# A change to a kernel

A Trainium2 kernel in raw Bass. Each change is traced through the code before it is run; then its result is given, and at the end why.

## The inputs

From the reference program:

~~~python
kernel_name = 'mk_gnn_preln_d1_gnn_r64_586c95'
~~~

The reference program's inputs, by name, type and shape:

~~~text
x: float32 [100000, 160]
src: int32 [25000]
dst: int32 [25000]
edge_attr_3: float32 [25000, 3]
edge_attr_64: float32 [25000, 64]
L0_gnn_W_skip0: float32 [64, 96]
L0_gnn_W_skip1: float32 [32, 32]
L0_gnn_W_nl0: float32 [64, 64]
L0_gnn_W_nl1: float32 [32, 32]
L0_gnn_W_fc1: float32 [64, 64]
L0_gnn_W_fc2: float32 [64, 224]
L0_gnn_W_out_s: float32 [96, 96]
L0_gnn_W_out_v: float32 [128, 32]
~~~

## The kernel

This version passes the check below. Parts that the changes do not touch are left out, as marked.

~~~python
from contextlib import ExitStack
import concourse.bass as bass
from concourse import mybir
ALU = mybir.AluOpType
ACT = mybir.ActivationFunctionType
F32 = mybir.dt.float32
F16 = mybir.dt.float16
BF16 = mybir.dt.bfloat16
I32 = mybir.dt.int32
AX_X = mybir.AxisListType.X
P = 128
EPS = 1e-5
def gnn_layer(nc, x, src, dst, edge_vec, edge_feat_t, w_skip0, w_skip1, w_nl0, w_nl1,
              w_fc1, w_fc2, w_out_s, w_out_v, out):
    N, F = x.shape
    S = w_skip0.shape[0]
    V = w_skip1.shape[0]
    SG = w_skip0.shape[1]
    W = w_fc2.shape[1]
    Z = SG + 3 * V
    assert (S, V, F, SG, W) == (64, 32, 160, 96, 224)
    ET, NT = src.shape
    GE = 4
    NG = NT // GE
    EF = w_fc1.shape[0]
    assert NT % GE == 0
    G = 8
    MN = P * G
    NM = -(-N // MN)
    LAST_P = (N - (NM - 1) * MN) // G
    assert N % G == 0
    BPM = G // 2
    NB = NM * BPM
    CAP = P // 2
    BR, BLOCK, BATCH = 20, 10, 5
    W_EVEN, W_ODD, SHARE, ROUND = 2.0 ** 4, 2.0 ** -12, 2.0 ** 16, 1.5 * 2.0 ** 23
    assert NT % BR == 0 and BR == 2 * BLOCK and BLOCK * ET < 2048 and ET * NT < 2 ** 15
    MW = 200
    LOCAL, NODE = Z, Z + 1
    TU = SG + 6 * V
    TS = 256
    messages = nc.dram_tensor("messages", (1 + ET * NT, MW), F32).ap()
    with ExitStack() as ctx:
        def sb(name, shape, dt=F32):
            return ctx.enter_context(nc.sbuf_tensor(name, shape, dt))
        def sem(name):
            return ctx.enter_context(nc.semaphore(name))
        ident = sb("ident", [P, P])
        tri_before = sb("tri_before", [ET, ET], F16)
        tri_rest = sb("tri_rest", [ET, ET], F16)
# ... lines 51 to 89 left out
        most_i = sb("most_i", [ET, 1], I32)
        wsk_a = sb("wsk_a", [P, SG + 2 * V])
        wsk_z = sb("wsk_z", [P, 4 * V])
        wnl_a = sb("wnl_a", [P, S + 2 * V])
        wnl_z = sb("wnl_z", [P, 4 * V])
        wfc1 = sb("wfc1", [2 * EF, 2 * EF])
        wfc2 = sb("wfc2", [2 * EF, W])
        wo_s = sb("wo_s", [S + V, SG])
        wo_v = sb("wo_v", [P, 2 * V])
        wo_u = sb("wo_u", [P, 2 * V])
# ... lines 100 to 102 left out
        both = sb("both", [ET, 2, BATCH])
# ... lines 104 to 108 left out
        D = 4
# ... lines 110 to 113 left out
        U, XU = 4, 8
        LV = 16
        SEED = 1597463007.0
        xb = sb("xb", [P, XU, G, F])
        n_stat = sb("n_stat", [P, 2, U * G, 6])
        n_sum = sb("n_sum", [P, 2, 5, U * G])
        n_seed = sb("n_seed", [P, 2, U * G], I32)
        n_step = sb("n_step", [P, 2, 2, U * G])
        n_rstd = sb("n_rstd", [P, 2, U * G])
        n_bias = sb("n_bias", [P, 2, U * G])
        nn = sb("nn", [P, 2, 2, F, 4])
        with ExitStack() as msg_ctx:
            def sb_msg(name, shape, dt=F32):
                return msg_ctx.enter_context(nc.sbuf_tensor(name, shape, dt))
            dst_g = sb_msg("dst_g", [P, D, GE], I32)
            xg = sb_msg("xg", [P, D, GE, F])
            ef = sb_msg("ef", [2 * EF, 2, 2 * ET])
            e_stat = sb_msg("e_stat", [ET, D, GE, 6])
            e_sum = sb_msg("e_sum", [ET, D, 5, GE])
            e_rstd = sb_msg("e_rstd", [ET, D, GE])
            e_bias = sb_msg("e_bias", [ET, D, GE])
            hn = sb_msg("hn", [ET, 2, F, GE])
            ht = sb_msg("ht", [P, 2, GE * ET])
            hz = sb_msg("hz", [P, 2, ET])
            hid = sb_msg("hid", [2 * EF, 2 * ET])
            w_sb = sb_msg("w_sb", [ET, 2, GE, W])
            tp = sb_msg("tp", [ET, 2, GE, 2 * TU])
            xvh = sb_msg("xvh", [ET, GE, 3, V])
            dot = sb_msg("dot", [ET, 2, GE, V])
            w4xv = sb_msg("w4xv", [ET, GE, 3, V])
            cr_a = sb_msg("cr_a", [ET, GE, 3, V])
            cr_b = sb_msg("cr_b", [ET, GE, 3, V])
            tpt = sb_msg("tpt", [P, 2, 3 * ET])
        RC = 10
        NC = NT // RC
        CREDIT = 2 * RC
        again = sb("again", [ET, 2, RC, MW])
        rel = sb("rel", [ET, 2, RC])
        macro_base = sb("macro_base", [ET, 1])
        iota_key = sb("iota_key", [ET, MN])
        key_hot = sb("key_hot", [ET, 2, MN])
        slot_m = sb("slot_m", [P, U, BPM], I32)
        mg = sb("mg", [P, U, BPM, MW])
        hot = sb("hot", [P, 2, BPM, P])
        nt_a = sb("nt_a", [P, 2, 4 * P])
        nt_z = sb("nt_z", [P, 2, P])
        sg = sb("sg", [P, 2, 4, V])
        ob = sb("ob", [P, U, G, F])
        s_in = sem("s_in")
        s_pad = sem("s_pad")
        s_w = sem("s_w")
        s_clr = sem("s_clr")
        s_const = sem("s_const")
        s_gp_steps = sem("s_gp_steps")
        s_dve_steps = sem("s_dve_steps")
        s_tab = sem("s_tab")
        s_sqrt = sem("s_sqrt")
        s_wready = sem("s_wready")
        s_row0 = sem("s_row0")
        s_held = sem("s_held")
        b_hot = sem("b_hot")
        b_pre = sem("b_pre")
        b_rank = sem("b_rank")
        b_off = sem("b_off")
        b_slot = sem("b_slot")
        b_split = sem("b_split")
        b_share = sem("b_share")
        b_dec = sem("b_dec")
        b_empty = sem("b_empty")
        b_const = sem("b_const")
        b_tab = sem("b_tab")
        b_rows_sb = sem("b_rows_sb")
        b_most = sem("b_most")
        b_fin = sem("b_fin")
        b_free = sem("b_free")
        b_last = sem("b_last")
        b_table = sem("b_table")
        e_idx = sem("e_idx")
        e_x = [sem(f"e_x{b}") for b in range(D)]
        e_f = [sem("e_f0"), sem("e_f1")]
        e_dot = sem("e_dot")
        e_cross = sem("e_cross")
        e_hu = sem("e_hu")
        e_fix = sem("e_fix")
        e_sums = sem("e_sums")
        e_var = sem("e_var")
        e_pw = sem("e_pw")
        e_ln = sem("e_ln")
        e_norm = sem("e_norm")
        e_t = sem("e_t")
        e_ht = sem("e_ht")
        e_h1 = sem("e_h1")
        e_hid = sem("e_hid")
        e_w = sem("e_w")
        e_wsb = sem("e_wsb")
        e_xs = sem("e_xs")
        e_px = sem("e_px")
        e_w4xv = sem("e_w4xv")
        e_gp = sem("e_gp")
        e_tp = sem("e_tp")
        e_tt = sem("e_tt")
        e_ttsb = sem("e_ttsb")
        e_m = sem("e_m")
        e_msb = sem("e_msb")
        e_st = [sem("e_st0"), sem("e_st1")]
        class Nodes:
            def __init__(self, name):
                self.x = [sem(f"{name}_x{u}") for u in range(XU)]
                self.idx = sem(f"{name}_idx")
                self.g = [sem(f"{name}_g{u}") for u in range(U)]
                self.root = sem(f"{name}_root")
                self.ln = sem(f"{name}_ln")
                self.norm = sem(f"{name}_norm")
                self.norm_d = sem(f"{name}_norm_d")
                self.t = sem(f"{name}_t")
                self.ht = sem(f"{name}_ht")
                self.hot = sem(f"{name}_hot")
                self.z = sem(f"{name}_z")
                self.sg = sem(f"{name}_sg")
                self.fs = sem(f"{name}_fs")
                self.mul = sem(f"{name}_mul")
                self.res = sem(f"{name}_res")
                self.st = [sem(f"{name}_st{u}") for u in range(U)]
        FIRST, SECOND, OPEN, ROUNDS = "first", "second", "open", "rounds"
        main = Nodes("n")
        redo = Nodes("r")
        r_iota = sem("r_iota")
        r_key = sem("r_key")
        r_m = [sem("r_m0"), sem("r_m1")]
        r_rel = sem("r_rel")
        r_base = sem("r_base")
        r_used = sem("r_used")
        weight_loads = [(wfc2[0:EF, :], w_fc2), (wfc2[EF:2 * EF, :], w_fc2)]
        for j in range(2):
            part = slice(EF * j, EF * j + EF)
            weight_loads.append((wfc1[part, part], w_fc1))
        weight_loads += [(wo_s[:, :], w_out_s), (wo_u[S:2 * S, V:2 * V], w_out_v[0:S, :]),
                         (wo_u[0:2 * V, 0:V], w_out_v[S:S + 2 * V, :]),
                         (wsk_a[0:S, 0:SG], w_skip0), (wnl_a[0:S, 0:S], w_nl0)]
        for j in range(2):
            weight_loads.append((wo_v[2 * V * j:2 * V * j + 2 * V, V * j:V * j + V], w_out_v[S:S + 2 * V, :]))
            rows = slice(S + V * j, S + V * j + V)
            weight_loads += [(wsk_a[rows, SG + V * j:SG + V * j + V], w_skip1),
                             (wnl_a[rows, S + V * j:S + V * j + V], w_nl1)]
        for j in range(4):
            cols = slice(V * j, V * j + V)
            weight_loads += [(wsk_z[j:P:4, cols], w_skip1), (wnl_z[j:P:4, cols], w_nl1)]
        def wait(eng, s, value):
            if not (isinstance(value, int) and value <= 0):
                eng.wait_ge(s, value)
        def earlier(q, b, depth, per):
            return q // depth * per if isinstance(q, int) else (q - b) * (per // depth)
        def edge_tiles(eng, body):
            def round_b(q):
                for k in range(BR):
                    body(q * BR + k, k, q)
            round_b(0)
            with eng.Fori(1, NT // BR - 1) as q:
                round_b(q)
            round_b(NT // BR - 1)
        def tile_exists(t):
            return not isinstance(t, int) or 0 <= t < NT
        def groups(eng, body):
            loops = (NG - 3 - D) // D
            for q in range(D):
                body(q, q % D)
            with eng.Fori(0, loops) as r:
                for b in range(D):
                    body(D * r + (D + b), b)
            for q in range(D * (loops + 1), NG + 3):
                body(q, q % D)
        def within(q):
            return not isinstance(q, int) or 0 <= q < NG
        def chunks(eng, body):
            with eng.Fori(0, NC // 2) as r:
                body(2 * r, 0)
                body(2 * r + 1, 1)
        def macros(eng, body):
            full = (NM - 4 - XU) // XU
            for i in range(XU):
                body(i, i % XU)
            with eng.Fori(0, full) as r:
                for u in range(XU):
                    body(XU * r + (XU + u), u)
            for i in range(XU + XU * full, NM):
                body(i, i % XU)
        def macro_exists(i):
            return not isinstance(i, int) or 0 <= i < NM
        with ExitStack() as psum_ctx:
            def ps(name, shape, dt=F32):
                return psum_ctx.enter_context(nc.psum_tensor(name, shape, dt))
            bank = [ps(f"bank{i}", [P, 1024]) for i in range(4)]
            p_cnt = [bank[0][0:ET, 512 * j:512 * j + NB] for j in range(2)]
            p_tab = [bank[1][:, 0:NB], bank[2][:, 0:NB]]
            p_t = bank[0][:, 0:GE * ET]
            p_h = p_t[:, 0:2 * ET]
            p_tz = bank[0][:, 512:512 + ET]
            p_w = bank[1][0:ET, :].rearrange("p (t c) -> p t c", c=TS)[:, :, 0:W]
            p_x = bank[2][0:ET, :].rearrange("p (t c) -> p t c", c=TS)[:, :, 0:F]
            p_xs = p_x[:, :, 0:S]
            p_xv = p_x[:, :, S:F].rearrange("p t (i k) -> p t i k", i=3)
            p_m = bank[3][0:ET, 0:2 * (V + Z)].rearrange("p (t c) -> p t c", c=V + Z)
            p_tt = bank[3][:, 512:512 + 3 * ET]
            q_t = [bank[0][:, 0:512], bank[0][:, 512:1024]]
            q_tz = [bank[1][:, 0:P], bank[1][:, 512:512 + P]]
            q_z = [bank[2 + h][:, :].rearrange("p (t c) -> p t c", c=TS) for h in range(2)]
            block = psum_ctx.enter_context(nc.Block())
            @block.sync
            def _(sp):
                sp.dma_start(src_i[:], src).then_inc(s_in, 16)
                sp.dma_start(vec[:], edge_vec).then_inc(s_in, 16)
                sp.wait_ge(s_pad, 1)
                sp.dma_start(dst_i[0:ET, :], dst).then_inc(s_in, 16)
                sp.wait_ge(s_clr, 1)
                for to, of in weight_loads:
                    sp.dma_start(to, of).then_inc(s_w, 16)
                sp.dma_start(messages[0:1, :], row0[:, :]).then_inc(s_row0, 16)
                def store_msgs(p, b):
                    sp.wait_ge(e_fix, p + 1)
                    rows = messages[bass.ds(p * (GE * ET) + 1, GE * ET), :]
                    sp.dma_start(rows.rearrange("(t p) c -> p t c", p=ET), msg[:, b, :, 0:MW]).then_inc(e_st[b], 16)
                def load_f(q, c):
                    wait(sp, e_h1, q - 1)
                    sp.dma_start(ef[:, c, :], edge_feat_t[bass.ds(q * (2 * EF), 2 * EF), :]).then_inc(e_f[c], 16)
                load_f(0, 0)
                def round_e(q, b):
                    if within(q + 1):
                        load_f(q + 1, 1 - b % 2)
                    if within(q - 3):
                        store_msgs(q - 3, 1 - b % 2)
                def nodes(n, every, parts=(FIRST, SECOND, OPEN, ROUNDS)):
                    def load_x(i, u):
                        rows = x[bass.ds(i * MN, MN), :].rearrange("(p g) f -> p g f", g=G)
                        sp.dma_start(xb[:, u, :, :], rows).then_inc(n.x[u], 16)
                    def load_last(u):
                        rows = x[(NM - 1) * MN:N, :].rearrange("(p g) f -> p g f", g=G)
                        sp.dma_start(xb[0:LAST_P, u, :, :], rows).then_inc(n.x[u], 16)
                    def store_o(i, u):
                        sp.wait_ge(n.res, i + 1)
                        if isinstance(i, int) and i == NM - 1:
                            rows = out[(NM - 1) * MN:N, :].rearrange("(p g) f -> p g f", g=G)
                            sp.dma_start(rows, ob[0:LAST_P, u % U, :, :]).then_inc(n.st[u % U], 16)
                        else:
                            rows = out[bass.ds(i * MN, MN), :].rearrange("(p g) f -> p g f", g=G)
                            sp.dma_start(rows, ob[:, u % U, :, :]).then_inc(n.st[u % U], 16)
                    if OPEN in parts:
                        for i in range(XU):
                            load_x(i, i)
                    if ROUNDS not in parts:
                        return
                    def round_n(i, u):
                        if macro_exists(i - 1):
# ... lines 366 to 368 left out
                        elif macro_exists(i + 7) and macro_exists(i - 1):
                            load_x(i + 7, (u + 7) % XU)
                        if every:
                            def chunk(k, b):
                                sp.wait_ge(r_used, RC * (i * NC + k - 1) + CREDIT)
                                rows = messages[bass.ds(k * (RC * ET) + 1, RC * ET), :]
                                sp.dma_start(again[:, b, :, :], rows.rearrange("(t p) c -> p t c", p=ET)
                                             ).then_inc(r_m[b], 16)
# ... lines 377 to 379 left out
                    for u in range(U):
                        sp.wait_ge(n.st[u], 16 * len(range(u, NM, U)))
                nodes(main, False, (OPEN,))
                groups(sp, round_e)
                nodes(main, False, (ROUNDS,))
                sp.wait_ge(b_fin, 1)
                with sp.If(sp.value_load(most_i[0:1, 0:1]) > CAP):
                    nodes(redo, True)
            @block.gpsimd
            def _(pool):
                pool.memset(dst_i[:], 0).then_inc(s_pad, 1)
                pool.memset(neg_half[:], -0.5).then_inc(s_const, 1)
                pool.memset(ident[:], 0.0).then_inc(s_gp_steps, 1)
                pool.memset(tri_before[:], 0.0).then_inc(s_gp_steps, 1)
                pool.memset(tri_rest[:], 0.0).then_inc(s_gp_steps, 1)
# ... lines 395 to 397 left out
                pool.wait_ge(s_gp_steps, 3)
                pool.affine_select(out=ident[:], in_=ident[:], compare_op=ALU.not_equal, fill=1.0, base=0,
                                   pattern=[[-1, P]], channel_multiplier=1).then_inc(s_const, 1)
                pool.affine_select(out=tri_before[:], in_=tri_before[:], compare_op=ALU.is_ge, fill=1.0, base=0,
# ... lines 402 to 404 left out
                def gathers(q, b):
                    wait(pool, e_norm, q - D + 1)
                    pool.wait_ge(e_idx, q + 1)
                    pool.sem_inc(s_held, 1)
                    for t in range(GE):
                        pool.indirect_dma_start(xg[:, b, t, :], None, x[:, :],
                                                bass.IndirectOffsetOnAxis(ap=dst_g[:, b, t:t + 1], axis=0)
                                                ).then_inc(e_x[b], 16)
                def scales(q, b):
                    pool.wait_ge(e_var, q + 1)
                    pool.tensor_tensor(e_rstd[:, b, :], e_sum[:, b, 4, :], neg_half[0:ET, 0:GE], ALU.pow).then_inc(e_pw, 1)
# ... lines 416 to 450 left out
                def round_e(q, b):
# ... lines 452 to 455 left out
                    if within(q - 1):
# ... lines 457 to 462 left out
                        pool.tensor_tensor(cr_a[:, :, 2, :], w4xv[:, :, 0, :],
                                           h[:, :, 1:2].to_broadcast((ET, GE, V)), ALU.mult).then_inc(e_gp, 1)
                def nodes(n, every):
                    def fetch(i, u):
                        m = u % U
                        wait(pool, n.z, 2 * (i - U) + 2)
                        pool.wait_ge(n.idx, i + 1)
                        pool.sem_inc(s_held, 1)
                        for k in range(BPM):
                            pool.indirect_dma_start(mg[:, m, k, :], None, messages[:, :],
                                                    bass.IndirectOffsetOnAxis(ap=slot_m[:, m, k:k + 1], axis=0)
                                                    ).then_inc(n.g[m], 16)
                    if not every:
                        fetch(0, 0)
                        fetch(1, 1)
                    def round_n(i, u):
                        if macro_exists(i + 2) and not every:
                            fetch(i + 2, (u + 2) % XU)
                    macros(pool, round_n)
# ... lines 482 to 485 left out
                pool.wait_ge(e_st[1], 16 * (NG // 2))
                nodes(main, False)
                pool.wait_ge(b_fin, 1)
                with pool.If(pool.value_load(most_i[0:1, 0:1]) > CAP):
                    pool.iota(iota_i[:], pattern=[[1, 4], [G, P]], base=0, channel_multiplier=0).then_inc(r_iota, 1)
                    nodes(redo, True)
            @block.vector
            def _(dve):
                steps = [0]
                def link(ins):
                    steps[0] += 1
                    ins.then_inc(s_dve_steps, 1)
                    dve.wait_ge(s_dve_steps, steps[0])
                for t in (wfc1, wo_v, wo_u, wsk_a, wsk_z, wnl_a, wnl_z, row0, zeros_w):
                    last = dve.memset(t[:], 0.0)
                link(last)
# ... lines 502 to 506 left out
                def rows_of(q, b):
                    wait(dve, e_x[b], earlier(q, b, D, 64))
                    dve.tensor_copy(dst_g[:, b, :], dst_i[:, bass.ds(q * GE, GE)]).then_inc(e_idx, 1)
# ... lines 510 to 537 left out
                def shift(bias, sums, rstd):
                    return dve.scalar_tensor_tensor(out=bias, in0=sums[:, 2, :], scalar=-0.5, in1=rstd,
                                                    op0=ALU.mult, op1=ALU.mult)
                def shift_e(q, b):
                    dve.wait_ge(e_pw, q + 1)
                    shift(e_bias[:, b, :], e_sum[:, b, :, :], e_rstd[:, b, :]).then_inc(e_ln, 1)
                def stats_e(q, b):
                    dve.wait_ge(e_x[b], earlier(q, b, D, 64) + 64)
                    wait(dve, e_norm, q - D + 1)
                    layer_norm(xg[0:ET, b, :, :], e_stat[:, b, :, :], e_sum[:, b, :, :], e_sums, 3 * q, e_var)
                dve.memset(empty[:, 0, :], 0.0)
                link(dve.memset(empty[:, 1, :], 0.5))
                def bins_of(t, k):
                    wait(dve, b_tab, t - BR + 1)
                    dve.tensor_scalar(bin_hot[:, k, :], iota_bin[0:ET, :], bin_of[:, bass.ds(t, 1)],
                                      weight[:, bass.ds(t, 1)], ALU.is_equal, ALU.mult).then_inc(b_hot, 1)
# ... lines 554 to 608 left out
                for j in range(2):
                    same, cross = slice(2 * V * j, 2 * V * j + V), slice(2 * V * j + V, 2 * V * j + 2 * V)
                    dve.tensor_scalar(wo_v[same, :], wo_v[same, :], 1.0 / 64.0, None, ALU.mult)
                    last = dve.tensor_scalar(wo_v[cross, :], wo_v[cross, :], 1.5 ** 0.5 / 64.0, None, ALU.mult)
                dve.tensor_scalar(wsk_a[:, SG:F], wsk_a[:, SG:F], 0.5, None, ALU.mult)
                last = dve.tensor_scalar(wsk_z[:], wsk_z[:], 0.5, None, ALU.mult)
                last.then_inc(s_wready, 1)
                dve.wait_ge(b_tab, NT)
# ... lines 617 to 645 left out
                def products(p, c):
# ... lines 647 to 656 left out
                    dve.tensor_tensor(xvh[:], h3.to_broadcast((ET, GE, 3, V)), p_xv, ALU.mult).then_inc(e_dot, 1)
                    parts = tp[:, c, :, SG:SG + 6 * V].rearrange("p t (i k) -> p t i k", i=3)
                    dve.tensor_tensor(tp[:, c, :, :].rearrange("p t (j k) -> p t j k", j=2)[:, :, :, 0:S],
                                      w[:, :, 0:2 * S].rearrange("p t (j k) -> p t j k", j=2),
# ... lines 661 to 679 left out
                def complete(p, c):
                    h3 = hat[:, bass.ds(p * GE, GE), 0:3].unsqueeze(3).to_broadcast((ET, GE, 3, V))
                    v = msg[:, c, :, SG:Z].rearrange("p t (i k) -> p t i k", i=3)
                    dve.wait_ge(e_msb, 2 * p + 2)
                    wait(dve, e_fix, p)
                    dve.tensor_tensor(hu[:], msg[:, c, :, Z:Z + V].unsqueeze(2).to_broadcast((ET, GE, 3, V)), h3,
                                      ALU.mult).then_inc(e_hu, 1)
                    dve.wait_ge(e_hu, p + 1)
                    dve.tensor_tensor(v, v, hu[:], ALU.add)
                    dve.tensor_copy(msg[:, c, :, LOCAL:NODE + 1], place_of[:, bass.ds(p * GE, GE), :]).then_inc(e_fix, 1)
                def round_e(q, b):
# ... lines 691 to 702 left out
                    if isinstance(q, int) and q == NG:
                        nodes(main, False, (FIRST,))
                    if isinstance(q, int) and q == NG + 2:
                        nodes(main, False, (SECOND, OPEN))
                def nodes(n, every, parts=(FIRST, SECOND, OPEN, ROUNDS)):
                    def stats_n(i, u, first=0, last=G):
                        if first == 0:
                            dve.wait_ge(n.x[u], earlier(i, u, XU, 16) + 16)
                        for g in range(first, last):
                            done = dve.bn_stats(n_stat[:, u // U, u % U * G + g, :], xb[:, u, g, :])
                        if last == G and (u % U == U - 1 or isinstance(i, int) and i == NM - 1):
                            done.then_inc(n.root, 1)
                    def level(i, u):
                        return (i - u) * (LV // U) + u // U * LV
                    def spread(i, u):
                        b, base = u // U, level(i, u)
                        stat, sums = n_stat[:, b, :, :], n_sum[:, b, :, :]
                        dve.wait_ge(n.root, base + 1)
                        dve.tensor_tensor(sums[:, 0, :], stat[:, :, 1], stat[:, :, 4], ALU.subtract)
                        dve.tensor_tensor(sums[:, 1, :], stat[:, :, 2], stat[:, :, 5], ALU.add)
                        dve.tensor_tensor(sums[:, 2, :], stat[:, :, 1], stat[:, :, 4], ALU.add).then_inc(n.root, 1)
                    def squares(i, u):
                        b, base = u // U, level(i, u)
                        sums = n_sum[:, b, :, :]
                        dve.wait_ge(n.root, base + 2)
                        dve.tensor_tensor(sums[:, 3, :], sums[:, 0, :], sums[:, 0, :], ALU.mult)
                        dve.tensor_scalar(sums[:, 1, :], sums[:, 1, :], 1.0 / F, EPS, ALU.mult, ALU.add).then_inc(n.root, 1)
                    def variance(i, u):
                        b, base = u // U, level(i, u)
                        sums = n_sum[:, b, :, :]
                        dve.wait_ge(n.root, base + 3)
                        dve.scalar_tensor_tensor(out=sums[:, 4, :], in0=sums[:, 3, :], scalar=0.25, in1=sums[:, 1, :],
                                                 op0=ALU.mult, op1=ALU.add).then_inc(n.root, 1)
                    def halve(i, u):
                        b, base = u // U, level(i, u)
                        dve.wait_ge(n.root, base + 4)
                        dve.tensor_scalar(n_seed[:, b, :], n_sum[:, b, 4, :].bitcast(I32), 1, None,
                                          ALU.logical_shift_right).then_inc(n.root, 1)
                    def seed(i, u):
                        b, base = u // U, level(i, u)
                        wait(dve, n.norm, 2 * (i - U))
                        dve.wait_ge(n.root, base + 5)
                        dve.tensor_scalar(n_rstd[:, b, :].bitcast(I32), n_seed[:, b, :], -1.0, SEED, ALU.mult,
                                          ALU.add).then_inc(n.root, 2)
                    def root_a(i, u, k):
                        b, base = u // U, level(i, u) + 3 * k
                        y = n_rstd[:, b, :]
                        dve.wait_ge(n.root, base + 7)
                        dve.tensor_tensor(n_step[:, b, 0, :], y, y, ALU.mult).then_inc(n.root, 1)
                    def root_b(i, u, k):
                        b, base = u // U, level(i, u) + 3 * k
                        dve.wait_ge(n.root, base + 8)
                        dve.scalar_tensor_tensor(out=n_step[:, b, 1, :], in0=n_step[:, b, 0, :], scalar=-0.5,
                                                 in1=n_sum[:, b, 4, :], op0=ALU.mult, op1=ALU.mult).then_inc(n.root, 1)
                    def root_c(i, u, k):
                        b, base = u // U, level(i, u) + 3 * k
                        y = n_rstd[:, b, :]
                        dve.wait_ge(n.root, base + 9)
                        dve.scalar_tensor_tensor(out=y, in0=n_step[:, b, 1, :], scalar=1.5, in1=y,
                                                 op0=ALU.add, op1=ALU.mult).then_inc(n.root, 1)
                    def shift_n(i, u):
                        b, base = u // U, level(i, u)
                        dve.wait_ge(n.root, base + 16)
                        shift(n_bias[:, b, :], n_sum[:, b, :, :], n_rstd[:, b, :]).then_inc(n.ln, U)
                    def hot_n(i, u, half):
                        m = u % U
                        if half == 0:
                            dve.wait_ge(n.g[m], earlier(i, m, U, 64) + 64)
                            wait(dve, n.z, 2 * (i - 2) + 2)
                        bins = slice(2 * half, 2 * half + 2)
                        made = dve.tensor_tensor(hot[:, u % 2, bins, :], iota_local[:].unsqueeze(1).to_broadcast((P, 2, P)),
                                                 mg[:, m, bins, LOCAL:LOCAL + 1].to_broadcast((P, 2, P)), ALU.is_equal)
                        if half == 1:
                            made.then_inc(n.hot, 1)
                    def gate(i, u, h):
                        if h == 0:
                            wait(dve, n.st[u % U], earlier(i, u % U, U, 16))
                        dve.wait_ge(n.sg, 2 * i + h + 1)
                        z = q_z[h]
                        o = ob[:, u % U, 4 * h:4 * h + 4, :]
                        dve.wait_ge(n.fs, 2 * i + h + 1)
                        for j in range(3):
                            part = slice(SG + V * j, SG + V * j + V)
                            last = dve.scalar_tensor_tensor(out=o[:, :, S + V * j:S + V * j + V], in0=sg[:, h, :, :], scalar=1.0,
                                                            in1=z[:, :, part], op0=ALU.add, op1=ALU.mult)
                        last.then_inc(n.mul, 1)
                    def residual(i, u):
                        dve.wait_ge(n.mul, 2 * i + 2)
                        o = ob[:, u % U, :, :]
                        dve.tensor_tensor(o, o, xb[:, u, :, :], ALU.add).then_inc(n.res, 1)
                    def places(i):
                        def chunk(k, b):
                            c = i * NC + k
                            dve.wait_ge(r_m[b], (c + (2 if b == 0 else 1)) // 2 * 16 if isinstance(c, int)
                                        else (c + (2 if b == 0 else 1)) * 8)
                            dve.tensor_scalar(rel[:, b, :], again[:, b, :, NODE], macro_base[:, :], None,
                                              ALU.subtract).then_inc(r_rel, 1)
                            dve.wait_ge(r_rel, c + 1)
                            for t in range(RC):
                                m = c * RC + t
                                dve.wait_ge(r_used, m - 1 + CREDIT)
                                dve.tensor_scalar(key_hot[:, t % 2, :], iota_key[:], rel[:, b, t:t + 1], None,
                                                  ALU.is_equal).then_inc(n.hot, 1)
# ... lines 806 to 808 left out
                    def norm_last(i, u):
                        wait(dve, n.t, 2 * (i - 2) + 1)
                        dve.wait_ge(n.ln, i - u % U + U)
                        c = u % U * G + 3
                        dve.tensor_scalar(nn[:, u % 2, 0, :, 3], xb[:, u, 3, :], n_rstd[:, u // U, c:c + 1],
                                          n_bias[:, u // U, c:c + 1], ALU.mult, ALU.add).then_inc(n.norm_d, 1)
                    if FIRST in parts:
# ... lines 816 to 842 left out
                    if ROUNDS not in parts:
                        return
                    if not every:
                        hot_n(0, 0, 0)
                        hot_n(0, 0, 1)
                    def round_n(i, u):
# ... lines 849 to 863 left out
                        if extract:
                            variance(j, w)
                        if macro_exists(i + 1) and not every:
                            hot_n(i + 1, after, 0)
                            if extract:
# ... lines 869 to 899 left out
                        elif measure:
                            stats_n(s, v)
                        if every:
                            places(i)
                        gate(i, u, 0)
# ... lines 905 to 909 left out
                groups(dve, round_e)
                nodes(main, False, (ROUNDS,))
                dve.wait_ge(b_fin, 1)
                with dve.If(dve.value_load(most_i[0:1, 0:1]) > CAP):
# ... lines 914 to 917 left out
                    dve.wait_ge(r_key, 1)
                    nodes(redo, True)
            @block.scalar
            def _(act):
                act.wait_ge(s_tab, 1)
                act.activation(vec_r[:], vec_d2[:], ACT.Sqrt).then_inc(s_sqrt, 1)
                def norm_e(q, b, tiles):
                    act.wait_ge(e_ln, q + 1)
                    wait(act, e_t, q - 1)
                    for t in tiles:
                        last = act.activation(hn[:, b % 2, :, t], xg[0:ET, b, t, :], ACT.Relu,
                                              bias=e_bias[:, b, t:t + 1], scale=e_rstd[:, b, t:t + 1])
                    if GE - 1 in tiles:
                        last.then_inc(e_norm, 1)
                act.wait_ge(b_const, 1)
                def tile_b(t, k, q):
                    if k % BATCH < BATCH - 1:
# ... lines 935 to 940 left out
                        r = k % BLOCK
                        act.activation(slot_v[:, r, :], off_slot[:, s, :], ACT.Relu, bias=row_no[:, r:r + 1],
                                       scale=neg_row[:, r:r + 1]).then_inc(b_slot, 1)
                    if isinstance(t, int) and t == BR - 1:
# ... lines 945 to 950 left out
                def round_e(q, b):
                    c = b % 2
                    def take(t):
                        p = q - 2
                        if within(p):
                            act.wait_ge(e_tt, GE * p + t + 1)
                            wait(act, e_m, GE * p + t - 1)
                            act.activation(tpt[:, t % 2, :], p_tt, ACT.Copy).then_inc(e_ttsb, 1)
                    def put(p, c, j):
                        if within(p):
                            act.wait_ge(e_m, GE * p + 2 * j + 2)
                            if j == 0:
                                wait(act, e_st[c], earlier(p, c, 2, 16))
                            act.activation(msg[:, c, 2 * j:2 * j + 2, :], p_m, ACT.Copy).then_inc(e_msb, 1)
                    if within(q):
                        act.wait_ge(e_t, q + 1)
                        wait(act, e_xs, q - 1)
                        act.activation(ht[:, c, :], p_t, ACT.Copy)
                        act.activation(hz[:, c, :], p_tz, ACT.Copy).then_inc(e_ht, 1)
                    put(q - 3, 1 - c, 1)
                    take(0)
                    if within(q):
                        act.wait_ge(e_h1, q + 1)
                        wait(act, e_w, q)
                        act.activation(hid[:], p_h, ACT.Relu).then_inc(e_hid, 1)
                    take(1)
                    if within(q + 1):
                        norm_e(q + 1, (b + 1) % D, range(0, 2))
                    take(2)
                    put(q - 2, c, 0)
                    if within(q + 1):
                        norm_e(q + 1, (b + 1) % D, range(2, 4))
                    take(3)
                    if within(q):
                        act.wait_ge(e_w, q + 1)
                        wait(act, e_tp, q - 1)
                        act.activation(w_sb[:, c, :, :], p_w, ACT.Copy).then_inc(e_wsb, 1)
                    if isinstance(q, int) and q == NG + 2:
                        nodes(main, False, (OPEN,))
                def nodes(n, every, parts=(FIRST, SECOND, OPEN, ROUNDS)):
                    def norm(i, u, h):
                        act.wait_ge(n.ln, i - u % U + U)
                        wait(act, n.t, 2 * (i - 2) + h + 1)
                        for g in range(4 * h, 4 * h + 3 + h):
                            c = u % U * G + g
                            last = act.activation(nn[:, u % 2, h, :, g % 4], xb[:, u, g, :], ACT.Relu,
                                                  bias=n_bias[:, u // U, c:c + 1], scale=n_rstd[:, u // U, c:c + 1])
                        last.then_inc(n.norm, 1)
                    def evacuate(i, h):
                        act.wait_ge(n.t, 2 * i + h + 1)
                        wait(act, n.z, 2 * i + h - 1)
                        act.activation(nt_a[:, h, :], q_t[h], ACT.Relu)
                        act.activation(nt_z[:, h, :], q_tz[h], ACT.Relu).then_inc(n.ht, 1)
                    def gates(i, u, h):
                        if h == 0:
                            wait(act, n.st[u % U], earlier(i, u % U, U, 16))
                        act.wait_ge(n.z, 2 * i + h + 1)
                        wait(act, n.mul, 2 * i + h - 1)
                        act.activation(sg[:, h, :, :], q_z[h][:, :, S:SG], ACT.Tanh, scale=0.5).then_inc(n.sg, 1)
                        act.activation(ob[:, u % U, 4 * h:4 * h + 4, 0:S], q_z[h][:, :, 0:S], ACT.Silu).then_inc(n.fs, 1)
                    def rows_of(i, u):
                        m = u % U
                        wait(act, n.g[m], earlier(i, m, U, 64))
                        act.activation(slot_m[:, m, :], slots_i[:, bass.ds(i * BPM, BPM)], ACT.Copy).then_inc(n.idx, 1)
                    if OPEN in parts:
                        norm(0, 0, 0)
                        norm(0, 0, 1)
                        if not every:
                            act.wait_ge(b_fin, 1)
                            for i in range(U):
                                rows_of(i, i)
                    if ROUNDS not in parts:
                        return
                    evacuate(0, 0)
                    def round_n(i, u):
                        if macro_exists(i - 1):
                            gates(i - 1, (u + 7) % XU, 1)
                        evacuate(i, 1)
                        if macro_exists(i + 1):
                            norm(i + 1, (u + 1) % XU, 0)
                        gates(i, u, 0)
                        if macro_exists(i + 1):
                            evacuate(i + 1, 0)
                            norm(i + 1, (u + 1) % XU, 1)
                        if macro_exists(i + 4) and not every:
                            rows_of(i + 4, (u + 4) % XU)
                    macros(act, round_n)
                    gates(NM - 1, (NM - 1) % XU, 1)
                groups(act, round_e)
                nodes(main, False, (ROUNDS,))
                act.wait_ge(b_fin, 1)
                with act.If(act.value_load(most_i[0:1, 0:1]) > CAP):
                    nodes(redo, True)
            @block.tensor
            def _(pe):
                pe.wait_ge(b_hot, 1)
                for o in (*p_cnt, *p_tab):
                    pe.matmul(o, zeros_h[0:ET, 0:o.shape[0]], zeros_h[0:ET, :], start=True, stop=False,
                              skip_group_check=True)
                def count(k, tri, of, stop=False):
                    return pe.matmul(p_cnt[k % 2], tri[:], bin_hot[:, of % BR, :], start=False, stop=stop,
                                     skip_group_check=True)
                def table(t, k, q):
                    if k % BLOCK == 0:
                        wait(pe, b_empty, 2 * q + k // BLOCK - 1)
                    if k % BATCH == BATCH - 1:
                        pe.wait_ge(b_last, BR // BATCH * q + k // BATCH + 1)
                    else:
                        pe.wait_ge(b_slot, (BR - BR // BATCH) * q + k - k // BATCH + 1)
                    closing = isinstance(t, int) and t >= NT - 2 * BLOCK and k % BLOCK == BLOCK - 1
                    pe.matmul(p_tab[k // BLOCK % 2], slot_v[:, k % BLOCK, :], bin_hot[:, k, :], start=False, stop=closing,
                              skip_group_check=True).then_inc(b_tab, 1)
                count(0, tri_before, 0).then_inc(b_pre, 1)
                pe.wait_ge(b_hot, 2)
                count(1, ones_h, 0)
                count(1, tri_before, 1).then_inc(b_pre, 1)
                def tile_b(t, k, q):
                    if tile_exists(t + 2):
                        pe.wait_ge(b_hot, t + 3)
                    pe.wait_ge(b_rank, t + 1)
                    count(k, tri_rest, k, not tile_exists(t + 2))
                    if tile_exists(t + 2):
                        count(k, ones_h, k + 1)
                        count(k, tri_before, k + 2).then_inc(b_pre, 1)
                    if tile_exists(t - BLOCK):
                        table(t - BLOCK, (k - BLOCK) % BR, q if k >= BLOCK else q - 1)
# ... lines 1077 to 1080 left out
                pe.wait_ge(s_w, 16 * len(weight_loads))
                idt = ident[0:ET, 0:ET]
                TURN = (0, SG, SG + P)
                def turn_rows(q, c):
                    pe.wait_ge(e_norm, q + 1)
                    wait(pe, e_ht, q)
                    wait(pe, e_hid, q)
                    for t in range(GE):
                        pe.transpose(p_t[:, t * ET:(t + 1) * ET], hn[:, c, 0:P, t], idt)
                    pe.transpose(p_tz, hn[:, c, P:F, :], idt).then_inc(e_t, 1)
                turn_rows(0, 0)
                def round_e(q, b):
                    p, c = q - 2, b % 2
                    def turn(t, p=p, c=c):
                        if not within(p):
                            return
                        if t == 0:
                            pe.wait_ge(e_tp, p + 1)
                        wait(pe, e_ttsb, GE * p + t)
                        for i in range(3):
                            last = pe.transpose(p_tt[:, i * ET:(i + 1) * ET], tp[:, c, t, TURN[i]:TURN[i] + P], idt)
                        last.then_inc(e_tt, 1)
                    def project(t):
                        if not within(p):
                            return
                        pe.wait_ge(e_ttsb, GE * p + t + 1)
                        if isinstance(p, int) and p + t == 0:
# ... lines 1108 to 1110 left out
                        a = tpt[:, t % 2, :]
                        pe.matmul(p_m[:, t % 2, 0:SG], a[0:SG, 0:ET], wo_s[:], start=(t % 2 == 0), stop=True,
                                  skip_group_check=True)
                        pe.matmul(p_m[:, t % 2, SG:SG + 2 * V], a[:, ET:2 * ET], wo_v[:], start=False, stop=True,
                                  skip_group_check=True)
                        last = pe.matmul(p_m[:, t % 2, SG + 2 * V:Z + V], a[:, 2 * ET:3 * ET], wo_u[:],
                                         start=False, stop=True, skip_group_check=True)
                        last.then_inc(e_m, 1)
                    def weights(tiles):
                        if not within(q):
                            return
                        if 0 in tiles:
                            pe.wait_ge(e_hid, q + 1)
                            wait(pe, e_wsb, q)
                        for t in tiles:
                            part = slice(EF * (t // 2), EF * (t // 2) + EF)
                            last = pe.matmul(p_w[:, t, :], hid[part, t % 2 * ET:(t % 2 + 1) * ET], wfc2[part, :],
                                             start=True, stop=True)
                        if GE - 1 in tiles:
                            last.then_inc(e_w, 1)
                    if within(q):
                        pe.wait_ge(e_f[c], earlier(q, c, 2, 16) + 16)
                        pe.wait_ge(e_ht, q + 1)
                        pe.matmul(p_h, wfc1[:], ef[:, c, :], start=True, stop=True).then_inc(e_h1, 1)
                    turn(1)
                    project(0)
                    weights((0, 2))
                    turn(2)
                    project(1)
                    weights((1, 3))
                    turn(3)
                    project(2)
                    if within(q + 1):
                        turn_rows(q + 1, 1 - c)
                    project(3)
                    turn(0, p + 1, 1 - c)
                    if within(q):
                        wait(pe, e_px, q)
                        for t in range(GE):
                            pe.matmul(p_x[:, t, 0:P], ht[:, c, t * ET:(t + 1) * ET], wnl_a[:],
                                      start=(t % 2 == 0), stop=True, skip_group_check=True)
                            if t % 2 == 1:
                                j = t // 2
                                last = pe.matmul(p_x[:, 2 * j:2 * j + 2, P:F], hz[:, c, :],
                                                 wnl_z[:, 2 * V * j:2 * V * j + 2 * V],
                                                 start=False, stop=True, skip_group_check=True)
                        last.then_inc(e_xs, 1)
                groups(pe, round_e)
                pe.wait_ge(e_msb, 2 * NG)
                def nodes(n, every):
                    def turn(i, u, h):
                        pe.wait_ge(n.norm, 2 * i + h + 1)
                        if h == 0:
                            pe.wait_ge(n.norm_d, i + 1)
                        wait(pe, n.ht, 2 * i + h - 1)
                        for t in range(4):
                            pe.transpose(q_t[h][:, t * P:(t + 1) * P], nn[:, u % 2, h, 0:P, t], ident[:])
                        pe.transpose(q_tz[h], nn[:, u % 2, h, P:F, :], ident[:]).then_inc(n.t, 1)
                    def skip(i, h):
                        z = q_z[h]
                        pe.wait_ge(n.ht, 2 * i + h + 1)
                        wait(pe, n.mul, 2 * i + h - 1)
                        for t in range(4):
                            pe.matmul(z[:, t, 0:F], nt_a[:, h, t * P:(t + 1) * P], wsk_a[:], start=(t % 2 == 0),
                                      stop=False, skip_group_check=True)
                            if t % 2 == 1:
                                j = t // 2
                                pe.matmul(z[:, 2 * j:2 * j + 2, F:Z], nt_z[:, h, :],
                                          wsk_z[:, 2 * V * j:2 * V * j + 2 * V],
                                          start=False, stop=every, skip_group_check=True)
                    def add(i, u, h):
                        pe.wait_ge(n.hot, i + 1)
                        for t in (0, 2, 1, 3):
                            slots = slice(CAP * (t // 2), CAP * (t // 2) + CAP)
                            pair = 2 * h + t % 2
                            last = pe.matmul(q_z[h][:, t, 0:Z], hot[slots, u % 2, pair, :], mg[slots, u % U, pair, 0:Z],
                                             start=False, stop=True, skip_group_check=True)
                        last.then_inc(n.z, 1)
                    def add_every(i):
                        def chunk(k, b):
                            for t in range(RC):
                                pe.wait_ge(n.hot, (i * NC + k) * RC + t + 1)
                                for g in range(G):
                                    last = pe.matmul(q_z[g // 4][:, g % 4, 0:Z], key_hot[:, t % 2, g * P:g * P + P],
                                                     again[:, b, t, 0:Z], start=False, stop=True, skip_group_check=True)
                                last.then_inc(r_used, 1)
                        chunks(pe, chunk)
                        for h in range(2):
                            pe.matmul(q_z[h][:, 0, 0:Z], zeros_w[:], again[:, 0, 0, 0:Z], start=False, stop=True,
                                      skip_group_check=True).then_inc(n.z, 1)
                    turn(0, 0, 0)
                    def round_n(i, u):
                        turn(i, u, 1)
                        skip(i, 0)
                        if not every:
                            add(i, u, 0)
                        if macro_exists(i + 1):
                            turn(i + 1, (u + 1) % XU, 0)
                        skip(i, 1)
                        if every:
                            add_every(i)
                        else:
                            add(i, u, 1)
                    macros(pe, round_n)
                nodes(main, False)
                pe.wait_ge(b_fin, 1)
                with pe.If(pe.value_load(most_i[0:1, 0:1]) > CAP):
                    pe.sem_inc(r_used, CREDIT)
                    nodes(redo, True)
_WEIGHTS = ["W_skip0", "W_skip1", "W_nl0", "W_nl1", "W_fc1", "W_fc2", "W_out_s", "W_out_v"]
def _swap(a, rows, cols):
    import numpy as _np
    n = a.shape[0]
    v = a[:, 64:].reshape(n, rows, cols).transpose(0, 2, 1).reshape(n, rows * cols)
    return _np.ascontiguousarray(_np.concatenate([a[:, :64], v], axis=1))
def layout(inputs):
    import numpy as _np
# ... lines 1228 to 1237 left out
    for name in _WEIGHTS:
        arrays[name] = _np.ascontiguousarray(_np.asarray(inputs[f"L0_gnn_{name}"]))
    return arrays
def kernel(**inputs):
    import concourse.bacc as _bacc
    from concourse import mybir as _mybir
    from concourse.bass_utils import run_bass_kernel_spmd as _run
    arrays = layout(inputs)
    nc = _bacc.Bacc("TRN2", target_bir_lowering=False, num_devices=1)
    args = [nc.dram_tensor(n, a.shape, _mybir.dt.from_np(a.dtype), kind="ExternalInput").ap()
            for n, a in arrays.items()]
    out = nc.dram_tensor("out_0_dram", arrays["x"].shape, _mybir.dt.float32, kind="ExternalOutput").ap()
    gnn_layer(nc, *args, out)
    r = _run(nc, [arrays], core_ids=[0])
    return _swap(r.results[0]["out_0_dram"], 3, 32)
~~~

## The check

Each version is built for the chip and then run in the instruction-level simulator with its race detector on. The run must end, and the outputs must be finite and agree with the reference within bounds. A version can fail by a data race, a semaphore race, a deadlock, NaN or inf, wrong values, a read of memory that it has not written, or a refusal by the build. The simulator fills memory that was never written with NaN and refuses most reads of bytes that still belong to an earlier tile.

## Change 1, to the kernel above

~~~diff
--- before.py
+++ after.py
@@ -155,8 +155,7 @@
         slot_m = sb("slot_m", [P, U, BPM], I32)
         mg = sb("mg", [P, U, BPM, MW])
         hot = sb("hot", [P, 2, BPM, P])
-        nt_a = sb("nt_a", [P, 2, 4 * P])
-        nt_z = sb("nt_z", [P, 2, P])
+        nt = sb("nt", [P, 2, 5 * P])
         sg = sb("sg", [P, 2, 4, V])
         ob = sb("ob", [P, U, G, F])
         s_in = sem("s_in")
@@ -314,8 +313,7 @@
             p_xv = p_x[:, :, S:F].rearrange("p t (i k) -> p t i k", i=3)
             p_m = bank[3][0:ET, 0:2 * (V + Z)].rearrange("p (t c) -> p t c", c=V + Z)
             p_tt = bank[3][:, 512:512 + 3 * ET]
-            q_t = [bank[0][:, 0:512], bank[0][:, 512:1024]]
-            q_tz = [bank[1][:, 0:P], bank[1][:, 512:512 + P]]
+            q_t = [bank[h][:, 0:5 * P] for h in range(2)]
             q_z = [bank[2 + h][:, :].rearrange("p (t c) -> p t c", c=TS) for h in range(2)]
             block = psum_ctx.enter_context(nc.Block())
             @block.sync
@@ -999,8 +997,7 @@
                     def evacuate(i, h):
                         act.wait_ge(n.t, 2 * i + h + 1)
                         wait(act, n.z, 2 * i + h - 1)
-                        act.activation(nt_a[:, h, :], q_t[h], ACT.Relu)
-                        act.activation(nt_z[:, h, :], q_tz[h], ACT.Relu).then_inc(n.ht, 1)
+                        act.activation(nt[:, h, :], q_t[h], ACT.Relu).then_inc(n.ht, 1)
                     def gates(i, u, h):
                         if h == 0:
                             wait(act, n.st[u % U], earlier(i, u % U, U, 16))
@@ -1165,19 +1162,29 @@
                         wait(pe, n.ht, 2 * i + h - 1)
                         for t in range(4):
                             pe.transpose(q_t[h][:, t * P:(t + 1) * P], nn[:, u % 2, h, 0:P, t], ident[:])
-                        pe.transpose(q_tz[h], nn[:, u % 2, h, P:F, :], ident[:]).then_inc(n.t, 1)
+                        pe.transpose(q_t[h][:, 4 * P:5 * P], nn[:, u % 2, h, P:F, :], ident[:]).then_inc(n.t, 1)
                     def skip(i, h):
                         z = q_z[h]
                         pe.wait_ge(n.ht, 2 * i + h + 1)
                         wait(pe, n.mul, 2 * i + h - 1)
-                        for t in range(4):
-                            pe.matmul(z[:, t, 0:F], nt_a[:, h, t * P:(t + 1) * P], wsk_a[:], start=(t % 2 == 0),
-                                      stop=False, skip_group_check=True)
-                            if t % 2 == 1:
-                                j = t // 2
-                                pe.matmul(z[:, 2 * j:2 * j + 2, F:Z], nt_z[:, h, :],
-                                          wsk_z[:, 2 * V * j:2 * V * j + 2 * V],
-                                          start=False, stop=every, skip_group_check=True)
+                        def scalars(t, start):
+                            pe.matmul(z[:, t, 0:SG], nt[0:S, h, t * P:(t + 1) * P], wsk_a[0:S, 0:SG],
+                                      start=start, stop=False, skip_group_check=True)
+                        def vectors(t, start):
+                            pe.matmul(z[:, t, SG:F], nt[S:P, h, t * P:(t + 1) * P], wsk_a[S:P, SG:F],
+                                      start=start, stop=False, skip_group_check=True)
+                        vectors(0, True)
+                        scalars(2, True)
+                        vectors(1, False)
+                        scalars(3, False)
+                        for j in range(2):
+                            pe.matmul(z[:, 2 * j:2 * j + 2, F:Z], nt[:, h, 4 * P:5 * P],
+                                      wsk_z[:, 2 * V * j:2 * V * j + 2 * V], start=False, stop=every,
+                                      skip_group_check=True)
+                        scalars(0, False)
+                        vectors(2, False)
+                        scalars(1, False)
+                        vectors(3, False)
                     def add(i, u, h):
                         pe.wait_ge(n.hot, i + 1)
                         for t in (0, 2, 1, 3):
~~~

### Trace

1. The diff, hunk by hunk.
- Hunk 1: `nt_a` [P,2,512] and `nt_z` [P,2,128] become one SBUF tensor `nt` [P,2,640], with the same bytes in total.
- Hunk 2: `q_t[h]` becomes `bank[h][:, 0:640]` and `q_tz` is removed. `q_z` stays on `bank[2]` and `bank[3]`.
- Hunk 3: `evacuate` has one Relu from `q_t[h]` to `nt[:, h, :]`, which carries `n.ht`.
- Hunk 4: the fifth transpose of `turn` writes `q_t[h][:, 512:640]`. `skip` splits each K=128 matmul on `nt_a` into `scalars` (partitions 0:64) and `vectors` (partitions 64:128) and reorders them. The z matmuls read `nt[:, h, 512:640]`.

2. PSUM geometry. Each `bank[i]` is [P,1024] fp32, 4 KiB per partition, so two hardware banks. Call them A (columns 0:512) and B (512:1024). Half h=0 uses `bank[0]` A for four transposes and `bank[0]` B columns 512:640 for the fifth. Half h=1 does the same in `bank[1]`. Every transpose output is 128 columns inside one hardware bank, and the two halves share no bank. In `q_z[h]`, with TS=256, rows t=0,1 lie in A and rows t=2,3 lie in B.

3. Can TensorE overwrite `q_t[h]` while ScalarE reads it? `turn` has `wait(pe, n.ht, 2 * i + h - 1)`. The evacuates run as (0,0), (0,1), (1,0) and so on, so evacuate(i,h) brings `n.ht` to 2i+h+1. turn(1,0) needs `n.ht` ≥ 1, which is evacuate(0,0). turn(1,1) needs 2, which is evacuate(0,1). turn(5,1) needs 10, which is evacuate(4,1). In each case this is the previous reader of the same half, and the increment now sits on the only read. In the other direction, `act.wait_ge(n.t, 2 * i + h + 1)` is met by the last transpose, and the Trainium skill, "TensorE: Matmul & The Clock Gate", states that matmuls complete in program order. Both directions are ordered.

4. First use after the edge phase. The old version wrote `bank[0]` A, `bank[0]` B and both halves of `bank[1]` in the node phase, and the new one touches the same four hardware banks. `pe.wait_ge(e_msb, 2 * NG)` precedes `nodes`. The last `put` runs in round q=NG+2, and it comes after ScalarE has waited through later steps than its `p_t`, `p_tz` and `p_w` copies. The newly touched bytes are `bank[1]` columns 128:512. Their edge reader is the `w_sb` copy, which feeds `e_tp`, then `turn`, `project`, `e_m` and `e_msb`. The VectorE link of that chain lies in `products`, which is partly left out. ScalarE is a strict FIFO, and the old `q_tz[0]` already wrote `p_w` bytes in the same hardware bank, read by the same single instruction, so the order needed is unchanged.

5. The ScalarE read of 640 fp32 columns spans two banks. The ScalarE limit for a PSUM free dimension is 4K, so the operand is legal. All 640 columns are written by `turn` on 128 partitions: the fifth input `nn[:, u % 2, h, P:F, :]` has 32×4 = 128 columns. Nothing unwritten is read.

6. The buffer `nt`. `evacuate` has `wait(act, n.z, 2 * i + h - 1)`: evacuate(1,0) needs `n.z` ≥ 1, raised by add(0,0), which follows skip(0,0) on TensorE. `skip` has `pe.wait_ge(n.ht, 2 * i + h + 1)` before its first read. The single activation writes the whole `nt[:, h, :]` before `n.ht` rises, which covers every slice read.

7. Values of the split. `wsk_a` is zeroed, then loaded with `w_skip0` at [0:64, 0:96] and `w_skip1` at [64:96, 96:128] and [96:128, 128:160]. It is block diagonal, so `scalars` gives columns 0:96 and `vectors` gives columns 96:160, the same sums as before. Both operands of `vectors` start at partition 64, and both of `scalars` start at partition 0, so the tile positions agree.

8. Written-bits. `vectors(0, True)` clears bank A on all four quadrants (M=128), and `scalars(2, True)` clears bank B. The later `start=False` writes are, in A, columns 352:416, then 160:192 and 416:448, then 0:96 and 256:352. In B they are row 3 0:96, the z columns, then rows 2 and 3 96:160. All are disjoint from earlier writes and find their bits clear, so they overwrite. `add` then accumulates on 0:192 of every row, where all bits are set. On the redo path both skips precede `add_every`, as before. The arithmetic is intact.

9. Row tiles. The Trainium skill, "PSUM — Partial Sum Buffer", states that different row tiles must not access one bank at the same time, that software has to synchronise them, and that two TensorE writes from different row tiles of one tiling mode into one bank and quadrant raise a collision. The order in `skip` is:
- v0: rows 64:128, bank A
- s2: rows 0:64, bank B
- v1: rows 64:128, bank A
- s3: rows 0:64, bank B
- z0: all rows, bank A
- z1: all rows, bank B
- s0: rows 0:64, bank A
- v2: rows 64:128, bank B
- s1: rows 0:64, bank A
- v3: rows 64:128, bank B

Within each group of four, a bank receives one row tile only. Between the groups stand two full-array matmuls, which occupy all rows. Matmuls start and end in program order, and a full-array matmul shares rows with both tiles, so v1 and s0 cannot stream together, nor s3 and v2.

10. The boundary with `add`, which follows with only `pe.wait_ge(n.hot, i + 1)` between. Its order is t=0 (slots 0:64, bank A), t=2 (slots 64:128, bank B), t=1 (rows 0:64, A), t=3 (rows 64:128, B). The tail of `skip` maps rows 0:64 to A and rows 64:128 to B, exactly as `add` does, so no bank sees two row tiles between the last four matmuls of `skip` and `add`. A reversed tail would have collided here, and this tail does not.

11. The boundary before `skip`. The previous writes to `q_z[h]` are from add(i-1,h), where A had rows 0:64, while v0 now writes A from rows 64:128. `wait(pe, n.mul, 2 * i + h - 1)` closes this: `n.mul` follows `gate`, which waits on `n.sg` and `n.fs`, which wait on `n.z` from the last matmul of that `add`. For skip(1,0) the value is 1, gate(0,0). For i=0 the earlier writers are edge matmuls, already complete behind `e_xs`/`e_m` and `e_msb`, with full transposes in between. On the redo path, `add_every` uses ET rows after v3, with `pe.wait_ge(n.hot, ...)` ahead of it; that path runs only when `most_i` exceeds CAP, which the printed lines do not decide.

12. No wait was removed and every semaphore count is unchanged: one `n.ht` and one `n.t` per half. SBUF and PSUM totals are the same.

13. Weighing. No fault follows from the printed lines. The riskiest new access is `scalars(0, False)` into bank A after `vectors(1, False)` from the other row tile, with no semaphore between them. The separation is the pair of full-array matmuls `pe.matmul(z[:, 2 * j:2 * j + 2, F:Z], nt[:, h, 4 * P:5 * P], ...)`. The Trainium skill does not say whether the race detector counts that as ordering, so a bank-conflict report remains the main alternative. The forecast is a pass.

Verdict before the run: it passes the check (chance of passing: 77 in 100).

### Result

The version failed with a data race.

~~~text
PsumBankConflict: PSUM bank conflict (core 0): PE WRITE(bank2) and the earlier PE WRITE(bank2) both use PSUM bank 4, partitions 0-31, and nothing orders them: the earlier instruction is PE instruction #2816 and engine PE is only synchronized with PE instructions through #2808. PSUM collision: two Tensor Engine matmuls from different row tiles (stationary operands at SBUF partitions 64 and 0, tiling mode 64x128) write the same PSUM bank quadrant (partitions 0-127 and 0-127) without ordering. The PE array runs different row tiles of one tiling mode concurrently; on trn2 this is NRT error 1004 (PSUM_COLLISION) at 4 or more fp32 columns per matmul and silently wrong sums at 1-2 columns.
Prior Instruction I-13722 :  PE Matmult out=[dt.float32@bank2_set+352:[[1024, 128], [1, 64]]] in=[dt.float32@wsk_a_set+10336:[[160, 64], [1, 64]], dt.float32@nt_set+82048:[[1280, 64], [1, 128]]] start_tensor_calc=False stop_tensor_calc=False tile_size=(64, 128) tile_position=(64, 0) 
Current Instruction I-13726 :  PE Matmult out=[dt.float32@bank2_set:[[1024, 128], [1, 96]]] in=[dt.float32@wsk_a_set:[[160, 64], [1, 96]], dt.float32@nt_set:[[1280, 64], [1, 128]]] start_tensor_calc=False stop_tensor_calc=False tile_size=(64, 128) tile_position=(0, 0) 
~~~

## Trying a fix

The message names two writes to bank2 columns 0:512: I-13722, output +352, tile_position (64, 0), is `vectors(1, False)`; I-13726, output +0, tile_position (0, 0), is `scalars(0, False)`. Both use tiling mode 64x128. The change's order puts only `scalars(3, False)` and two full-array matmuls between them, and PE is synchronized only through #2808, while the earlier write is #2816. Step 9 took the full-array matmuls for a separation; they signal nothing. `scalars(3, False)` before `vectors(2, False)` repeats the slip in the other hardware bank, and both halves share the code. A repair must order the first four row-tiled matmuls before the last four. One completion increment on `scalars(3, False)`, waited for before `scalars(0, False)`, covers both banks, because matmuls complete in program order. Reordering alone cannot, since each bank receives both row tiles.

~~~diff
--- before.py
+++ after.py
@@ -229,4 +229,5 @@
                 self.hot = sem(f"{name}_hot")
                 self.z = sem(f"{name}_z")
+                self.tiles = sem(f"{name}_tiles")
                 self.sg = sem(f"{name}_sg")
                 self.fs = sem(f"{name}_fs")
@@ -1169,6 +1170,6 @@
                         wait(pe, n.mul, 2 * i + h - 1)
                         def scalars(t, start):
-                            pe.matmul(z[:, t, 0:SG], nt[0:S, h, t * P:(t + 1) * P], wsk_a[0:S, 0:SG],
-                                      start=start, stop=False, skip_group_check=True)
+                            return pe.matmul(z[:, t, 0:SG], nt[0:S, h, t * P:(t + 1) * P], wsk_a[0:S, 0:SG],
+                                             start=start, stop=False, skip_group_check=True)
                         def vectors(t, start):
                             pe.matmul(z[:, t, SG:F], nt[S:P, h, t * P:(t + 1) * P], wsk_a[S:P, SG:F],
@@ -1177,9 +1178,10 @@
                         scalars(2, True)
                         vectors(1, False)
-                        scalars(3, False)
+                        scalars(3, False).then_inc(n.tiles, 1)
                         for j in range(2):
                             pe.matmul(z[:, 2 * j:2 * j + 2, F:Z], nt[:, h, 4 * P:5 * P],
                                       wsk_z[:, 2 * V * j:2 * V * j + 2 * V], start=False, stop=every,
                                       skip_group_check=True)
+                        pe.wait_ge(n.tiles, 2 * i + h + 1)
                         scalars(0, False)
                         vectors(2, False)
~~~

`n.tiles` rises once per half, so `2 * i + h + 1` is exactly the current half's count, and the next increment comes after the wait. It orders both pairs of row tiles. The tail still matches `add`, and `n.mul` guards the next `skip`. The two added semaphores fit within the 256 on the core, of which some are reserved. The remaining risks are that the checker wants the increment on each earlier matmul itself, or that a further fault was hidden at the edge-to-node boundary or on the redo path; both look small. Chance of passing: 88 in 100.

The patched version passed the check.

The run confirms that the completion wait orders the row tiles of both banks and that no further fault shows; it does not test the chip, where the patched version was not run. The printed lines do not show whether the run took the redo path, so the pass may say nothing about that path. The patch cures the fault and keeps the merged `nt` and the split matmuls. It gives up any overlap of the last four row-tiled matmuls with the first four. The printed lines show no other place to mend.

## Why change 1 failed

The rule is in the Trainium skill, "PSUM — Partial Sum Buffer": different row tiles may not use one bank at once, and software must synchronise them. Before the change `skip` used only full-array matmuls, and `add` keeps rows 0:64 on one bank and rows 64:128 on the other, so no bank received two row tiles without a wait between them.

A true overlap gives error 1004 on a chip at 4 or more fp32 columns per matmul. Whether the two full-array matmuls already prevent the overlap there was not run.

The trace in hindsight. Step 9 listed the order correctly and cited the right rule, then closed with "a full-array matmul shares rows with both tiles, so v1 and s0 cannot stream together". That was an inference, not an ordering the check accepts. The Trainium skill, "TensorE: Matmul & The Clock Gate", gives in-order start and end, and its concurrent row tiles satisfy both, so program order does not exclude overlap. The step's own list showed bank A going from rows 64:128 to rows 0:64, and bank B the reverse, with no `wait_ge` in `skip` after `vectors(0, True)`.

Step 13 named exactly this pair as the main alternative, yet forecast a pass at 77. Its "No fault follows from the printed lines" was false: the rule and the list in step 9 were enough to find the unordered pair. Step 12's "No wait was removed" was true but missed that the split created the need for a new wait, which the patched version supplies. Step 10, on the boundary with `add`, holds with the patch.

To carry over. When a full-array matmul is split into row tiles, list for each PSUM bank and quadrant the sequence of tile positions that write it, and at each change of row tile within one tiling mode look for a semaphore wait that implies the completion of the earlier matmul, or of a matmul issued after it, as in the patch, or for an explicit drain of TensorE. Program order, or full-array matmuls in between, did not count as ordering in this check.
